# Expert down-projection rewritten to a feature-major product with an evacuation and PE transposes, plus rope-table loads split per column chunk

A Trainium2 kernel in raw Bass, reviewed for correctness before it was run.

## The reference

~~~python
import numpy as np
import jax
import jax.numpy as jnp
def _softmax(x, axis=-1):
    return jax.nn.softmax(x, axis=axis)
def _gelu(x):
    return jax.nn.gelu(x, approximate=True)
def _silu(x):
    return jax.nn.silu(x)
def _sigmoid(x):
    return jax.nn.sigmoid(x)
def _layernorm(x, axis=-1, eps=1e-05):
    m = jnp.mean(x, axis=axis, keepdims=True)
    v = jnp.var(x, axis=axis, keepdims=True)
    return (x - m) / jnp.sqrt(v + eps)
def _scatter_add(tgt, idx, src, axis=0):
    return tgt.at[idx].add(src)
def _segment_sum(src, seg, n):
    return jax.ops.segment_sum(src, seg, n)
kernel_name = 'mk_seq_postln_d1_jaxref_r8_3904c6'
def setup_inputs(seed: int=0):
    np.random.seed(seed)
    _w = jnp.asarray
    def _L0_attn_setup():
        import jax, jax.numpy as jnp
        import numpy as np
        D_MODEL, N_HEADS, BATCH, SEQ = (128, 16, 2, 256)
        def get_freqs(seq, n_dim):
            inv_freq = 1.0 / 10000.0 ** (jnp.arange(0, n_dim, 2, dtype=jnp.float32) / n_dim)
            pos = jnp.arange(seq, dtype=jnp.float32)
            return pos[:, None] * inv_freq[None, :]
        def rope(x, freq):
            cos = jnp.cos(freq)[None, :, None, :]
            sin = jnp.sin(freq)[None, :, None, :]
            x1, x2 = (x[..., ::2], x[..., 1::2])
            r1 = x1 * cos - x2 * sin
            r2 = x1 * sin + x2 * cos
            return jnp.stack([r1, r2], axis=-1).reshape(x.shape)
        key = jax.random.key(seed)
        ks = jax.random.split(key, 5)
        w_scale = 0.01
        return {'x': jax.random.normal(ks[0], (BATCH, SEQ, D_MODEL), dtype=jnp.float32), 'qw': jax.random.normal(ks[1], (D_MODEL, D_MODEL), dtype=jnp.float32) * w_scale, 'kw': jax.random.normal(ks[2], (D_MODEL, D_MODEL), dtype=jnp.float32) * w_scale, 'vw': jax.random.normal(ks[3], (D_MODEL, D_MODEL), dtype=jnp.float32) * w_scale, 'ow': jax.random.normal(ks[4], (D_MODEL, D_MODEL), dtype=jnp.float32) * w_scale}
    _L0_attn_in = _L0_attn_setup()
    def _L0_ffn_setup():
        import jax, jax.numpy as jnp
        import numpy as np
        B, S, D, F, E, K = (4, 256, 128, 512, 4, 2)
        key = jax.random.key(seed)
        k = jax.random.split(key, 6)
        x = jax.random.normal(k[0], (B, S, D), jnp.float32)
        router_w = jax.random.normal(k[1], (D, E), jnp.float32) * D ** (-0.5)
        router_b = jnp.zeros((E,), jnp.float32)
        w1 = jax.random.normal(k[2], (E, D, F), jnp.float32) * 0.02
        w3 = jax.random.normal(k[3], (E, D, F), jnp.float32) * 0.02
        w2 = jax.random.normal(k[4], (E, F, D), jnp.float32) * 0.02
        return {'x': x, 'router_w': router_w, 'router_b': router_b, 'w1': w1, 'w3': w3, 'w2': w2}
    _L0_ffn_in = _L0_ffn_setup()
    _d = {'L0_attn_x': _L0_attn_in['x'], 'L0_attn_qw': _L0_attn_in['qw'], 'L0_attn_kw': _L0_attn_in['kw'], 'L0_attn_vw': _L0_attn_in['vw'], 'L0_attn_ow': _L0_attn_in['ow'], 'L0_ffn_router_w': _L0_ffn_in['router_w'], 'L0_ffn_router_b': _L0_ffn_in['router_b'], 'L0_ffn_w1': _L0_ffn_in['w1'], 'L0_ffn_w3': _L0_ffn_in['w3'], 'L0_ffn_w2': _L0_ffn_in['w2']}
    _x0 = _d['L0_attn_x']
    _d['L0_attn_x'] = jax.random.normal(jax.random.fold_in(jax.random.key(seed), 1), (2, 1024, 128), dtype=_x0.dtype)
    del _x0
    return _d
def reference(L0_attn_x, L0_attn_qw, L0_attn_kw, L0_attn_vw, L0_attn_ow, L0_ffn_router_w, L0_ffn_router_b, L0_ffn_w1, L0_ffn_w3, L0_ffn_w2):
    def _L0_attn_ref(x, qw, kw, vw, ow):
        import jax, jax.numpy as jnp
        import numpy as np
        D_MODEL, N_HEADS, BATCH, SEQ = (128, 16, 2, 256)
        def get_freqs(seq, n_dim):
            inv_freq = 1.0 / 10000.0 ** (jnp.arange(0, n_dim, 2, dtype=jnp.float32) / n_dim)
            pos = jnp.arange(seq, dtype=jnp.float32)
            return pos[:, None] * inv_freq[None, :]
        def rope(x, freq):
            cos = jnp.cos(freq)[None, :, None, :]
            sin = jnp.sin(freq)[None, :, None, :]
            x1, x2 = (x[..., ::2], x[..., 1::2])
            r1 = x1 * cos - x2 * sin
            r2 = x1 * sin + x2 * cos
            return jnp.stack([r1, r2], axis=-1).reshape(x.shape)
        batch, seq, dim = x.shape
        n_heads = N_HEADS
        n_dim = dim // n_heads
        Q = (x @ qw).astype(jnp.float32).reshape(batch, seq, n_heads, n_dim)
        K = (x @ kw).astype(jnp.float32).reshape(batch, seq, n_heads, n_dim)
        V = (x @ vw).astype(jnp.float32).reshape(batch, seq, n_heads, n_dim)
        freq = get_freqs(seq, n_dim)
        Q = rope(Q, freq)
        K = rope(K, freq)
        Q = jnp.transpose(Q, (0, 2, 1, 3))
        K = jnp.transpose(K, (0, 2, 1, 3))
        V = jnp.transpose(V, (0, 2, 1, 3))
        scale = jnp.sqrt(jnp.float32(n_dim))
        score = jnp.einsum('bhqd,bhkd->bhqk', Q, K) / scale
        causal = jnp.tril(jnp.ones((1, 1, seq, seq), dtype=jnp.float32))
        score = score - 10000000000.0 * (1.0 - causal)
        score = score - jnp.max(score, axis=-1, keepdims=True)
        weights = jax.nn.softmax(score, axis=-1)
        attn = jnp.einsum('bhqk,bhkd->bhqd', weights, V)
        merged = jnp.transpose(attn, (0, 2, 1, 3)).reshape(batch, seq, dim)
        return (merged @ ow).astype(x.dtype)
    def _L0_ffn_ref(x, router_w, router_b, w1, w3, w2):
        import jax, jax.numpy as jnp
        import numpy as np
        B, S, D, F, E, K = (4, 256, 128, 512, 4, 2)
        b, s, d = x.shape
        T = b * s
        e = router_w.shape[1]
        xf = x.reshape(T, d)
        logits = xf @ router_w + router_b
        probs = jax.nn.softmax(logits, axis=-1)
        top_p, top_i = jax.lax.top_k(probs, K)
        top_p = top_p / jnp.sum(top_p, axis=-1, keepdims=True)
        gates = jnp.zeros((T, e), xf.dtype).at[jnp.arange(T)[:, None], top_i].add(top_p)
        h = jax.nn.silu(jnp.einsum('td,edf->etf', xf, w1)) * jnp.einsum('td,edf->etf', xf, w3)
        expert_out = jnp.einsum('etf,efd->etd', h, w2)
        out = jnp.einsum('te,etd->td', gates, expert_out)
        return out.reshape(b, s, d)
    x = L0_attn_x
    x = _layernorm(x + _L0_attn_ref(x, L0_attn_qw, L0_attn_kw, L0_attn_vw, L0_attn_ow), axis=-1)
    x = _layernorm(x + _L0_ffn_ref(x, L0_ffn_router_w, L0_ffn_router_b, L0_ffn_w1, L0_ffn_w3, L0_ffn_w2), axis=-1)
    return x
_drawn_inputs = setup_inputs
def setup_inputs(seed=0):
    import zlib
    import numpy as np
    out = dict(_drawn_inputs(seed))
    spreads = {'L0_ffn_router_b': (0.0, 0.8)}
    factors = {'L0_attn_qw': 8.0,
     'L0_attn_kw': 8.0,
     'L0_attn_vw': 8.0,
     'L0_attn_ow': 8.0,
     'L0_ffn_router_w': 8.0,
     'L0_ffn_w1': 6.408,
     'L0_ffn_w3': 6.392,
     'L0_ffn_w2': 6.372}
    for name, (base, spread) in spreads.items():
        noise = np.random.default_rng([zlib.crc32(name.encode()), seed]).standard_normal(out[name].shape)
        drawn = base * np.exp(spread * noise) if base else spread * noise
        out[name] = jnp.asarray(drawn.astype(out[name].dtype))
    for name, factor in factors.items():
        out[name] = (out[name] * factor).astype(out[name].dtype)
    return out
~~~

## The kernel before

This version passed the check below.

Parts that the change does not touch are left out, as marked.

~~~python
from contextlib import ExitStack
import numpy as np
import concourse.bass as bass
from concourse import mybir
F32 = mybir.dt.float32
F32R = mybir.dt.float32r
BF16 = mybir.dt.bfloat16
ALU = mybir.AluOpType
ACT = mybir.ActivationFunctionType
AX = mybir.AxisListType
P = 128
B, S, D = 2, 1024, 128
H = 16
DH = D // H
E, F = 4, 512
T = B * S
EPS = 1e-5
GH = 4
QD = P // GH
NG = H // GH
GROUPS = B * NG
CH = 512
NC = S // CH
CHUNKS = T // CH
TI = CH // P
NB = CH // QD
KT = S // P
QROWS = 3 * DH + 2
KROWS = 3 * DH
MASKED = -1e30
FT = F // P
UNITS = E * FT
S_UNITS = [(0, j, 0) for j in range(CH // QD)]
S_UNITS += [(1, j, half) for j in range(CH // QD, S // QD) for half in range(2)]
T_UNITS = [(c, kt, h) for c in range(NC) for kt in range(TI * (c + 1)) for h in range(GH)]
NS = len(S_UNITS)
NT = len(T_UNITS)
SEG_S = [sum(u[0] == c for u in S_UNITS) for c in range(NC)]
SEG_T = [sum(u[0] == c for u in T_UNITS) for c in range(NC)]
NPV = NT // GH
SB = 3
TB = 3
HB = 4
PB = 3
C_STEPS = 15
C_FROM, C_EVERY = 4, 3
PROJ_FIRST = 6
PROJ_AT = (4, 9, 13)
S_LATE, S_EARLY = 0, 2
MROWS_AT, NORM_AT, MROWS0_AT, NORM0_AT = 5, 12, 21, 27
def stage_plan(with_s, with_t):
# ... lines 52 to 60 left out
    if not with_t:
        for unit in s_units:
# ... lines 63 to 66 left out
            if done_s == SEG_S[0] + 5:
                plan.append(("MROWS", 0))
    for x, ((c, kt, h), ahead) in enumerate(t_units):
        at = T_UNITS.index((c, kt, h)) + NT * ahead
        plan.append(("T", c, kt, h, ahead))
        if not with_s and at >= C_FROM and (at - C_FROM) % C_EVERY == 0 and (at - C_FROM) // C_EVERY < C_STEPS:
            plan.append(("C", (at - C_FROM) // C_EVERY))
        part = min(1, t_work(t_units[S_LATE:x + 1]) / max(1, t_work(t_units[S_LATE:len(t_units) - S_EARLY])))
        while done_s < len(s_units) and s_work(s_units[:done_s + 1]) <= part * s_work(s_units):
            plan.append(("S", *s_units[done_s]))
            done_s += 1
        if h == GH - 1 and with_t and not with_s:
            t = at // GH - 2
            if t >= 0:
                plan.append(("PV", int(t >= TI), t - TI * (t >= TI)))
            if t == TI - 1:
                plan.append(("OCOPY", 0))
        elif h == GH - 1 and with_t:
            if kt >= 1:
                plan.append(("PV", c, kt - 1))
            else:
                before = NC - 1 if ahead else c - 1
                plan.append(("PV", before, TI * (before + 1) - 1))
                plan.append(("OCOPY", before))
        if with_t and at == MROWS_AT:
            plan.append(("MROWS", NC - 1))
        if with_t and at == NORM_AT:
            plan.append(("NORM", NC - 1))
        if with_s and with_t and at == MROWS0_AT:
            plan.append(("MROWS", 0))
        if with_t and at == NORM0_AT:
            plan.append(("NORM", 0))
    assert done_s == len(s_units)
    if not with_s:
        plan += [("PV", NC - 1, KT - 2), ("PV", NC - 1, KT - 1)]
        plan.append(("OCOPY", NC - 1))
        plan.append(("NORM", NC - 1))
    plan.append(("END",))
    uses = iter(range(len(plan)))
    return [(*step, next(uses)) if step[0] in ("MROWS", "NORM") else step for step in plan]
PROLOGUE = stage_plan(True, False)
STEADY = stage_plan(True, True)
LAST = stage_plan(False, True)
SMALL_0 = sum(x[0] in ("MROWS", "NORM") for x in PROLOGUE)
SMALL = sum(x[0] in ("MROWS", "NORM") for x in STEADY)
PIECE = 3 * E * F // (GROUPS - 2)
assert NS % SB == 0 and NT % TB == 0 and NPV % PB == 0
W2_LAG = 3
Y_STEP = FT + W2_LAG
STAT_STEP = Y_STEP + UNITS - FT + 1
VAR_STEP = RSTD_STEP = STAT_STEP + 1
Z_STEP = VAR_STEP + 1
HEAD = Z_STEP + 1 - UNITS
assert C_STEPS <= UNITS and Y_STEP + UNITS > Z_STEP
def transformer_block(nc, x_tok, x_feat, qw, kw, vw, ow, router_w, router_b, w_all,
                      cos_t, sin_t, ident_d, mask_d, tri_d, out):
    nc.disable_value_cache = True
    ctx = ExitStack()
    with ctx:
        def sb(name, shape, dt=F32):
            return ctx.enter_context(nc.sbuf_tensor(name, shape, dt))
        def sem(name):
            return ctx.enter_context(nc.semaphore(name))
        bank = [ctx.enter_context(nc.psum_tensor(f"bank{i}", [P, CH], F32)) for i in range(8)]
        s_bank, t_bank, o_bank, small_bank = bank[0:3], bank[3:6], bank[6], bank[7]
        q_dram = nc.dram_tensor("q_scratch", (B * H, QROWS, S), F32).ap()
        k_dram = nc.dram_tensor("k_scratch", (B * H, QD, S), F32).ap()
        cos_sb, sin_sb = sb("cos_sb", [P, S]), sb("sin_sb", [P, S])
        ident = sb("ident", [P, P])
        mask_f = sb("mask_f", [P, QD])
        ident_b, mask_b = sb("ident_b", [P, P], BF16), sb("mask_b", [P, QD], BF16)
# ... lines 138 to 143 left out
        w_raw = sb("w_raw", [P, PIECE])
        w_hi, w_lo = sb("w_hi", [P, 3 * E * F], F32R), sb("w_lo", [P, 3 * E * F], F32R)
        by_cos, by_sin = sb("by_cos", [P, 2, CH]), sb("by_sin", [P, 2, CH])
        roped = sb("roped", [P, 2, CH])
# ... lines 148 to 150 left out
        v_op = [sb(f"v_op{u}", [P, KT, GH, QD]) for u in range(2)]
        num = sb("num", [P, PB, GH, CH])
        maxima = sb("maxima", [P, 2, S // QD])
        neg_max = [sb(f"neg_max{c}", [P, 2 * CH // QD]) for c in range(NC)]
# ... lines 155 to 158 left out
        v_tok = sb("v_tok", [P, T // P, D])
        mg_w, mg_t, x1_w, x1_tw = (sb(n, [P, CH]) for n in ("mg_w", "mg_t", "x1_w", "x1_tw"))
        resid = sb("resid", [P, CH])
        x1 = xT[:, :].rearrange("p (t d) -> p t d", d=D)
        flat = [q_op[u][:, :, :, :].rearrange("p j h q -> p (j h q)") for u in range(2)]
        x1_hi, x1_lo = flat[0][:, 0:T], flat[0][:, T:2 * T]
        stats, mv = sb("stats", [P, TI, 6]), sb("mv", [P, TI, 2])
        veps, rstd, minus_half = sb("veps", [P, TI]), sb("rstd", [P, TI]), sb("minus_half", [P, TI])
        logits = sb("logits", [P, TI, E])
        gt, ge = sb("gt", [P, TI, E, E]), sb("ge", [P, TI, E, E])
        rank, chosen = sb("rank", [P, TI, E]), sb("chosen", [P, TI, E])
        top, gate_w, second = sb("top", [P, TI]), sb("gate_w", [P, TI, E]), sb("second", [P, TI])
        gates = sb("gates", [P, T // P, E])
        hid_hi, hid_lo = (flat[1][:, i * HB * CH:(i + 1) * HB * CH].rearrange("p (n t) -> p n t", n=HB)
                          for i in range(2))
        hid, silu_sb = num[:, 0, :, :], num[:, 1, 0:2, :]
        y_sb, z_sb = (num[:, 2, i, :].rearrange("p (i d) -> p i d", i=TI) for i in range(2))
        ld_proj, ld_v, ld_tab, ld_res, ld_small = (sem(n) for n in (
            "ld_proj", "ld_v", "ld_tab", "ld_res", "ld_small"))
        ld_x = [sem(f"ld_x{ch}") for ch in range(CHUNKS)]
        ld_w = sem("ld_w")
        zeros_stored = sem("zeros_stored")
        ops_filled = sem("ops_filled")
        q_loaded = [[sem(f"q_loaded{u}{c}") for c in range(NC)] for u in range(2)]
        k_loaded = [[sem(f"k_loaded{u}{c}") for c in range(NC)] for u in range(2)]
        v_laid = [sem(f"v_laid{u}") for u in range(2)]
        rot_ready, proj_ready, turned, roped_ready, hi_ready, lo_ready = (sem(n) for n in (
            "rot_ready", "proj_ready", "turned", "roped_ready", "hi_ready", "lo_ready"))
        hilo_stored = [sem(f"hilo_stored{i}") for i in range(2)]
        v_proj, v_cleared, v_copied = (sem(n) for n in ("v_proj", "v_cleared", "v_copied"))
        s_ready, s_reduced = sem("s_ready"), sem("s_reduced")
        t_ready, t_exped = sem("t_ready"), sem("t_exped")
        masked, pv_done, o_copied = sem("masked"), sem("pv_done"), sem("o_copied")
        max_split, small_ready, small_read = sem("max_split"), sem("small_ready"), sem("small_read")
        rows_loaded = [sem(f"rows_loaded{c}") for c in range(NC)]
        dve_step, dve_turn, pool_turn = sem("dve_step"), sem("dve_turn"), sem("pool_turn")
        w_split, w_hi_done, small_cast = sem("w_split"), sem("w_hi_done"), sem("small_cast")
        c_mg, c_mgt, c_mgs, c_y, c_var, c_rstd, c_x1, c_x1t, c_hi, c_log, c_lo, c_tanh, c_store, c_top = (
            sem(n) for n in ("c_mg", "c_mgt", "c_mgs", "c_y", "c_var", "c_rstd", "c_x1", "c_x1t",
                             "c_hi", "c_log", "c_lo", "c_tanh", "c_store", "c_top"))
        c_done, c_x1s = sem("c_done"), sem("c_x1s")
        f_ab, f_silu, f_hid, f_hi, f_lo, f_y = (sem(n) for n in (
            "f_ab", "f_silu", "f_hid", "f_hi", "f_lo", "f_y"))
        f_w2 = sem("f_w2")
        c_step, f_step = sem("c_step"), sem("f_step")
        f_var, f_rstd, f_z = sem("f_var"), sem("f_rstd"), sem("f_z")
        out_stored = sem("out_stored")
        block = ctx.enter_context(nc.Block())
        @block.sync
        def _(sp):
            sp.sem_inc(out_stored, 16)
            for w, i in ((qw, 0), (kw, 2)):
                sp.dma_start(wqk[:, i, :], w).then_inc(ld_proj, 16)
            for ch in range(CHUNKS):
                sp.dma_start(xT[:, ch * CH:(ch + 1) * CH], x_feat[:, ch * CH:(ch + 1) * CH]).then_inc(ld_x[ch], 16)
                if ch == 0:
                    sp.dma_start(cos_sb[:, :], cos_t).then_inc(ld_tab, 16)
                    sp.dma_start(sin_sb[:, :], sin_t).then_inc(ld_tab, 16)
                    sp.dma_start(wv[:, :], vw).then_inc(ld_v, 16)
            for dst, src in ((ident[:, :], ident_d), (mask_f[:, :], mask_d)):
                sp.dma_start(dst, src).then_inc(ld_small, 16)
            sp.wait_ge(ops_filled, 1)
            sp.dma_start(q_dram[:, KROWS:QROWS, :],
                         flat[0][0:B * H * 2, 0:S].bitcast(F32))\
                .then_inc(zeros_stored, 16)
            sp.wait_ge(ops_filled, 2)
            for b in range(B):
                sp.dma_start(k_dram[b * H:(b + 1) * H, KROWS:QD, :], k_op[0][:, :].bitcast(F32))\
                    .then_inc(zeros_stored, 16)
            def load_q(n, u, c):
                for h in range(GH):
                    sp.dma_start(q_op[u][h * QD:h * QD + QROWS, c * NB:(c + 1) * NB, h, :].bitcast(F32),
                                 q_dram[bass.ds(n * GH + h, 1), :, c * CH:(c + 1) * CH]
# ... lines 232 to 236 left out
            def store(n):
                ch, is_k = divmod(n, 2)
                b, c = divmod(ch, NC)
                cols = slice(c * CH, (c + 1) * CH)
                heads = slice(b * H, (b + 1) * H)
                dram = k_dram if is_k else q_dram
                hi_at, lo_at = ((0, 2), 1) if is_k else ((0, 1), 2)
                sp.wait_ge(hi_ready, n + 1)
                for r in hi_at:
                    sp.dma_start(dram[heads, r * DH:(r + 1) * DH, cols],
                                 rope_hi[:, n % 2, :])\
                        .then_inc(hilo_stored[n % 2], 16)
                sp.wait_ge(lo_ready, n + 1)
                sp.dma_start(dram[heads, lo_at * DH:(lo_at + 1) * DH, cols],
                             rope_lo[:, n % 2, :])\
                    .then_inc(hilo_stored[n % 2], 16)
# ... lines 253 to 272 left out
            for dst, src in ((wo[:, :], ow), (rw[:, :], router_w),
                             (tri[:, :, :], tri_d), (rb[:, :], router_b.partition_broadcast(P))):
                sp.dma_start(dst, src).then_inc(ld_small, 16)
            sp.dma_start(x_res[:, :, :], x_tok.rearrange("(t p) d -> p t d", p=P)).then_inc(ld_res, 16)
            def stage(plan, s, u, small, load=False):
                n = s - 1
# ... lines 279 to 315 left out
        def _(pool):
            for credit in (w_split,):
                pool.sem_inc(credit, 1)
            pool.memset(flat[0].bitcast(F32), 0.0).then_inc(ops_filled, 1)
            pool.memset(k_op[0][:, :].bitcast(F32), 1.0).then_inc(ops_filled, 1)
# ... lines 321 to 333 left out
            def stage(plan, n, u, split=False):
                for step in plan:
                    if plan is STEADY and step == ("T", 1, 1, 0, 0):
                        pool.wait_ge(pv_done, PB + NPV * n)
                        lay_v((n + 1) % NG, (n + 1) // NG, u)
# ... lines 339 to 369 left out
            def experts(ch, n):
                if 1 <= n <= UNITS:
                    m = n - 1
                    pool.wait_ge(f_hi, ch * UNITS + m + 1)
                    pool.wait_ge(f_w2, ch * UNITS + m + 1)
                    pool.tensor_tensor(hid_lo[:, m % HB, :], hid[:, m % HB, :], hid_hi[:, m % HB, :].bitcast(F32),
                                       ALU.subtract).then_inc(f_lo, 1)
                if n == RSTD_STEP:
                    pool.wait_ge(f_var, ch + 1)
# ... lines 379 to 392 left out
        def _(act):
            for credit in (c_hi, c_mgs, c_store, o_copied):
                act.sem_inc(credit, 1)
            act.wait_ge(ld_proj, 32)
            for i in (0, 2):
                pair = wqk[:, i, :].rearrange("p (n two) -> p n two", two=2)
                turn = wqk[:, i + 1, :].rearrange("p (n two) -> p n two", two=2)
                act.activation(turn[:, :, 0], pair[:, :, 1], ACT.Copy, scale=-1.0)
                act.activation(turn[:, :, 1], pair[:, :, 0], ACT.Copy).then_inc(rot_ready, 1)
            for n in range(2 * CHUNKS):
                if n == 4:
                    act.wait_ge(ld_small, 16 * 2)
                    act.activation(ident_b[:, :], ident[:, :], ACT.Copy).then_inc(small_cast, 1)
                    act.activation(mask_b[:, :], mask_f[:, :], ACT.Copy).then_inc(small_cast, 1)
                if n % 2 == 1:
                    ch = n // 2
                    act.wait_ge(v_proj, ch + 1)
                    act.activation(v_tok[:, ch * TI:(ch + 1) * TI, :].rearrange("p k d -> p (k d)"),
                                   bank[3][:, :], ACT.Copy).then_inc(v_copied, 1)
                act.wait_ge(roped_ready, n + 1)
                if n >= 2:
                    act.wait_ge(hilo_stored[n % 2], 3 * 16 * (n // 2))
                act.activation(rope_hi[:, n % 2, :].bitcast(F32R), roped[:, n % 2, :], ACT.Copy)\
                    .then_inc(hi_ready, 1)
            act.sem_inc(t_exped, TB)
            def stage(plan, n, split=False):
                scale = float(DH) ** -0.5
                for step in plan:
                    if split and step == ("T", 0, 0, 0, 1):
                        act.wait_ge(ld_w, (n + 1) * 16)
                        act.activation(w_hi[:, bass.ds(n * PIECE, PIECE)], w_raw[:, :], ACT.Copy)\
                            .then_inc(w_hi_done, 1)
                    if step[0] == "T":
# ... lines 426 to 430 left out
                        if h == 0:
                            act.wait_ge(pv_done, NPV * n + t + 1)
                        act.activation(num[:, t % PB, h, off:CH], t_bank[k % TB][:, off:CH], ACT.Exp, scale=scale)\
                            .then_inc(t_exped, 1)
                    if step[0] == "OCOPY":
                        c = step[1]
                        act.wait_ge(pv_done, PB + NPV * n + (TI if c == 0 else NPV))
                        act.wait_ge(small_ready, SMALL_0 + SMALL * n + (2 if c == NC - 1 else 0))
                        act.activation(o_sb[c][:, :], o_bank[:, :], ACT.Copy).then_inc(o_copied, 1)
                    if step[0] == "C":
                        between(0, 0, 0, step[1], first=True)
# ... lines 442 to 446 left out
            def between(ch, b, c, r, first=False):
                turns = bank[0] if first else bank[7]
                if r == 0:
                    act.wait_ge(small_read, SMALL_0 + (GROUPS - first) * SMALL)
                    act.wait_ge(c_mgt, 1 + ch)
                    act.activation(mg_w[:, :].rearrange("p (i g r) -> p i g r", i=TI, g=NG),
                                   merged[:, bass.ds(b * NG + 1, NG), bass.ds(c * TI, TI), :]
                                   .rearrange("p g i r -> p i g r"), ACT.Copy).then_inc(c_mg, 1)
                if r == 1:
                    act.wait_ge(c_mgt, 1 + ch + 1)
                    act.wait_ge(c_y, 1 + ch)
                    act.activation(mg_t[:, :], turns[:, :], ACT.Copy).then_inc(c_mgs, 1)
                if r == 7:
                    act.wait_ge(c_x1t, 1 + ch + 1)
                    act.activation(x1_hi[:, bass.ds(ch * CH, CH)], turns[:, :], ACT.Copy).then_inc(c_hi, 1)
                if r == 8:
                    act.wait_ge(c_log, 1 + ch)
                    act.wait_ge(c_lo, 1 + ch + 1)
                    act.activation(x1_tw[:, :], turns[:, :], ACT.Copy).then_inc(c_x1s, 1)
                if r == 9:
                    act.wait_ge(c_x1, 1 + ch + 1)
                    act.activation(x1[:, bass.ds(ch * TI, TI), :].rearrange("p i d -> p (i d)"), x1_w[:, :], ACT.Copy)\
                        .then_inc(c_store, 1)
                if r == 12:
                    act.wait_ge(c_top, 1 + ch + 1)
                    act.wait_ge(c_done, ch * 2 + 1)
                    act.activation(gate_w[:, :, :], logits[:, :, :], ACT.Tanh).then_inc(c_tanh, 1)
            def experts_hi(ch, n):
                if 1 <= n <= UNITS:
                    m = n - 1
                    act.wait_ge(f_hid, ch * UNITS + m + 1 + 2)
                    act.wait_ge(f_w2, ch * UNITS + m + 1)
                    act.activation(hid_hi[:, m % HB, :], hid[:, m % HB, :], ACT.Copy).then_inc(f_hi, 1)
            def experts_silu(ch, n):
                if n < UNITS:
                    act.wait_ge(f_ab, ch * UNITS + n + 1)
                    act.wait_ge(f_hid, ch * UNITS + n + 1)
                    act.activation(silu_sb[:, n % 2, :], bank[2 * (n % 2)][:, :], ACT.Silu).then_inc(f_silu, 1)
            stage(LAST, GROUPS - 1)
            for n in range(HEAD):
                experts_hi(0, n)
                experts_silu(0, n)
            with act.Fori(0, CHUNKS - 1) as i:
                for n in range(HEAD, HEAD + UNITS):
                    experts_hi(i, n)
                    if n >= UNITS:
                        experts_hi(i + 1, n - UNITS)
                    between(i + 1, (i + 1) // NC, (i + 1) % NC, n - HEAD)
                    experts_silu(i, n)
                    if n >= UNITS:
                        experts_silu(i + 1, n - UNITS)
            for n in range(HEAD, Z_STEP + 1):
                experts_hi(CHUNKS - 1, n)
                experts_silu(CHUNKS - 1, n)
        @block.vector
        def _(dve):
            for credit in (c_lo, c_done, c_x1, c_top, f_y, f_z):
                dve.sem_inc(credit, 1)
            dve.sem_inc(f_y, 1)
            steps = [0]
            def step_done(ins, looped=None):
                steps[0] += 1
                ins.then_inc(dve_step, 1)
                dve.wait_ge(dve_step, steps[0])
            dve.sem_inc(s_reduced, SB)
            dve.sem_inc(f_hid, 2)
            dve.sem_inc(f_lo, HB)
            for u in range(2):
                dve.memset(v_op[u][:, :, :, :], 0.0).then_inc(v_cleared, 1)
            dve.wait_ge(v_cleared, 2)
            for u in range(2):
                dve.memset(v_op[u][:, :, :, DH:DH + 1], 1.0).then_inc(v_cleared, 1)
            dve.wait_ge(ld_tab, 32)
            def split_rope(n):
                dve.wait_ge(hi_ready, n + 1)
                if n >= 2:
                    dve.wait_ge(hilo_stored[n % 2], 3 * 16 * (n // 2))
                dve.tensor_tensor(rope_lo[:, n % 2, :].bitcast(F32R), roped[:, n % 2, :], rope_hi[:, n % 2, :],
                                  ALU.subtract).then_inc(lo_ready, 1)
            def rotate(n):
                if n < 2 * CHUNKS:
                    c = n // 2 % NC
                    cols = slice(c * CH, (c + 1) * CH)
                    pair = 4 + 2 * (n % 2)
                    dve.wait_ge(proj_ready, n + 1)
                    if n >= 2:
                        dve.wait_ge(roped_ready, n - 1)
                    dve.tensor_tensor(by_cos[:, n % 2, :], bank[pair][:, :], cos_sb[:, cols], ALU.mult)
                    dve.tensor_tensor(by_sin[:, n % 2, :], bank[pair + 1][:, :], sin_sb[:, cols], ALU.mult)\
                        .then_inc(turned, 1)
                if n >= 1:
                    split_rope(n - 1)
            for n in range(PROJ_FIRST):
                rotate(n)
            def split_max(s, c, chain):
                m = CH // QD
                js = slice(c * m, (c + 1) * m)
                top_m = maxima[:, 0, js]
                dve.wait_ge(s_reduced, SB + NS * s + sum(SEG_S[:c + 1]))
                if c > 0:
# ... lines 547 to 553 left out
            def stage(plan, s, chain, small):
                done = 0
                for step in plan:
# ... lines 557 to 577 left out
                    if step[0] == "NORM":
                        _, c, use = step
                        slot = s - 1 if c == NC - 1 and use < SMALL - 1 else s
                        view = small_bank[:, :].rearrange("p (i h r) -> p i h r", i=TI, h=GH)
                        dve.wait_ge(small_ready, small + use + 1)
# ... lines 583 to 604 left out
            def variance(step_sem, chain, var_sem):
                for i in range(TI):
                    dve.wait_ge(step_sem, chain + (i + 1))
                    dve.sem_inc(dve_turn, 1)
                    dve.bn_aggr(mv[:, i, :], stats[:, i, :]).then_inc(step_sem, 1)
                dve.wait_ge(step_sem, chain + 2 * TI)
# ... lines 611 to 615 left out
            def between(ch, r, first=False):
                C_CHAIN = 1 + 2 * TI + 12
                turns = bank[0] if first else bank[7]
                def then(ins, k):
                    ins.then_inc(c_step, 1)
# ... lines 621 to 665 left out
                    dve.wait_ge(c_tanh, ch + 1)
                    dve.tensor_scalar(gate_w[:, :, :], gate_w[:, :, :], 0.5, 0.5, ALU.mult, ALU.add)\
                        .then_inc(c_done, 1)
                    dve.wait_ge(c_done, 1 + 2 * ch + 1)
                    dve.tensor_tensor(gates[:, bass.ds(ch * TI, TI), :], gate_w[:, :, :], chosen[:, :, :],
                                      ALU.mult).then_inc(c_done, 1)
                    dve.wait_ge(c_done, 1 + 2 * ch + 2)
            def experts(ch, n):
                if n < UNITS:
                    dve.wait_ge(f_silu, ch * UNITS + n + 1)
                    dve.wait_ge(f_lo, ch * UNITS + n + 1)
                    dve.tensor_tensor(hid[:, n % HB, :], bank[2 * (n % 2) + 1][:, :], silu_sb[:, n % 2, :],
                                      ALU.mult).then_inc(f_hid, 1)
                if n >= Y_STEP and (n - Y_STEP) % FT == 0 and n < Y_STEP + UNITS:
                    e = (n - Y_STEP) // FT
                    dve.wait_ge(f_w2, ch * UNITS + (FT * (e + 1) + HB))
                    dve.wait_ge(f_y, 2 + ch * E + e)
                    if e == 0:
                        dve.wait_ge(f_z, ch + 1)
                        dve.wait_ge(c_store, 1 + ch + 1)
                    for i in range(TI):
                        before = y_sb[:, i, :] if e else \
                            x1[:, bass.ds(ch * TI + i, 1), :].rearrange("p i d -> p (i d)")
                        ins = dve.scalar_tensor_tensor(
                            y_sb[:, i, :], bank[4 + e % 2][:, i * D:(i + 1) * D],
                            gates[:, bass.ds(ch * TI + i, 1), e:e + 1].rearrange("p i e -> p (i e)"),
                            before, ALU.mult, ALU.add)
                    ins.then_inc(f_y, 1)
                if n == STAT_STEP:
                    dve.wait_ge(f_y, 2 + ch * E + E)
                    statistics(lambda i: y_sb[:, i, :], f_step)
                if n == VAR_STEP:
                    variance(f_step, ch * (2 * TI), f_var)
                if n == Z_STEP:
                    dve.wait_ge(out_stored, ch * 16 + 16)
                    dve.wait_ge(f_rstd, ch + 1)
                    normalise(lambda i: y_sb[:, i, :], lambda i: z_sb[:, i, :], f_z)
            dve.wait_ge(ld_small, 16 * 6)
            dve.wait_ge(ld_res, 16)
            stage(LAST, GROUPS, last_base, SMALL_0 + (GROUPS - 1) * SMALL)
            for n in range(HEAD):
                experts(0, n)
            with dve.Fori(0, CHUNKS - 1) as i:
                for n in range(HEAD, HEAD + UNITS):
                    if n >= UNITS:
# ... lines 711 to 716 left out
        def _(pe):
            for credit in (c_mgt, c_y, c_log, c_x1t):
                pe.sem_inc(credit, 1)
            pe.wait_ge(rot_ready, 2)
            def project(n):
# ... lines 722 to 726 left out
                for turn in range(2):
                    ins = pe.matmul(bank[4 + 2 * (n % 2) + turn][:, :], wqk[:, 2 * is_k + turn, :],
                                    xT[:, ch * CH:(ch + 1) * CH], start=True, stop=True)
                ins.then_inc(proj_ready, 1)
                if not is_k:
                    if ch == 0:
                        pe.wait_ge(ld_v, 16)
                    else:
                        pe.wait_ge(v_copied, ch)
                    for i in range(TI):
                        ins = pe.matmul(bank[3][:, i * D:(i + 1) * D],
                                        xT[:, ch * CH + i * P:ch * CH + (i + 1) * P], wv[:, :], start=True, stop=True)
                    ins.then_inc(v_proj, 1)
            for n in range(PROJ_FIRST):
                project(n)
            pe.wait_ge(ld_small, 16 * 2)
            pe.wait_ge(small_cast, 2)
            pe.sem_inc(pv_done, PB)
            def stage(plan, s, u, turn_u, turn_v, small):
                n = s - 1
# ... lines 747 to 752 left out
                for step in plan:
                    if step[0] == "S":
# ... lines 755 to 767 left out
                        ins.then_inc(s_ready, 1)
                    if step[0] == "P" and step[1] < 2 * CHUNKS:
                        project(step[1])
                    if step[0] == "P" and step[1] == 2 * CHUNKS:
                        pe.wait_ge(turned, 2 * CHUNKS)
                        pe.wait_ge(v_copied, CHUNKS)
# ... lines 774 to 784 left out
                    if step[0] == "PV":
# ... lines 786 to 794 left out
                        for h in range(GH):
                            ins = pe.matmul(o_bank[h * QD:(h + 1) * QD, off:CH], v_op[v][:, kt, h, :],
                                            num[:, t % PB, h, off:CH], start=kt == 0, stop=kt == TI * (c + 1) - 1,
                                            tile_position=(0, h * QD))
                        ins.then_inc(pv_done, 1)
                    if step[0] == "MROWS":
# ... lines 801 to 803 left out
                        pe.wait_ge(small_read, small + use)
                        pe.transpose(small_bank[0:2 * CH // QD, 0:P], neg_max[c][:, :], ident[:, :])\
                            .then_inc(small_ready, 1)
                    if step[0] == "NORM":
# ... lines 808 to 811 left out
                        for i in range(TI):
                            ins = pe.transpose(small_bank[:, i * P:(i + 1) * P], o_sb[c][:, i * P:(i + 1) * P],
                                               ident[:, :])
                        ins.then_inc(small_ready, 1)
                    if step[0] == "C":
# ... lines 817 to 823 left out
            def between(ch, r, first=False):
                turns = bank[0] if first else bank[7]
                if r == 0:
                    pe.wait_ge(c_mg, ch + 1)
                    pe.wait_ge(c_top, 1 + ch)
                    for i in range(TI):
                        ins = pe.transpose(turns[:, i * P:(i + 1) * P], mg_w[:, i * P:(i + 1) * P], ident[:, :])
                    ins.then_inc(c_mgt, 1)
                if r == 1:
# ... lines 833 to 837 left out
                if r == 6:
                    pe.wait_ge(c_x1, 1 + ch + 1)
                    for i in range(TI):
                        ins = pe.transpose(turns[:, i * P:(i + 1) * P], x1_w[:, i * P:(i + 1) * P], ident[:, :])
                    ins.then_inc(c_x1t, 1)
                if r == 8:
# ... lines 844 to 848 left out
            def experts(ch, n):
                if n < UNITS:
                    if n == 0:
                        pe.wait_ge(c_lo, 1 + ch + 1)
                    pe.wait_ge(f_hid, ch * UNITS + n + 1)
                    for w in range(2):
                        at = slice(w * E * F + n * P, w * E * F + (n + 1) * P)
                        for k, (ws, xs) in enumerate(((w_hi, x1_hi), (w_hi, x1_lo), (w_lo, x1_hi))):
                            ins = pe.matmul(bank[2 * (n % 2) + w][:, :], ws[:, at], xs[:, bass.ds(ch * CH, CH)],
                                            start=k == 0, stop=k == 2)
                    ins.then_inc(f_ab, 1)
                if W2_LAG <= n < UNITS + W2_LAG:
                    m = n - W2_LAG
                    e, f = divmod(m, FT)
                    if f == 0:
                        pe.wait_ge(f_y, ch * E + e + 1)
                    pe.wait_ge(f_lo, ch * UNITS + m + 1 + HB)
                    at = slice(2 * E * F + m * P, 2 * E * F + (m + 1) * P)
                    for i in range(TI):
                        for k, (ws, hs) in enumerate(((w_hi, hid_hi), (w_lo, hid_hi), (w_hi, hid_lo))):
                            ins = pe.matmul(bank[4 + e % 2][:, i * D:(i + 1) * D],
                                            hs[:, m % HB, i * P:(i + 1) * P], ws[:, at],
                                            start=f == 0 and i == 0 and k == 0,
                                            stop=f == FT - 1 and i == TI - 1 and k == 2)
                    ins.then_inc(f_w2, 1)
            pe.wait_ge(s_reduced, SB + NS * GROUPS)
            pe.wait_ge(w_split, 1 + GROUPS - 2)
            pe.wait_ge(ld_small, 16 * 6)
            stage(LAST, GROUPS, 0, 0, GROUPS // 2, SMALL_0 + (GROUPS - 1) * SMALL)
            pe.wait_ge(c_top, 2)
            pe.sem_inc(f_w2, HB)
            for n in range(HEAD):
                experts(0, n)
            pe.wait_ge(small_read, SMALL_0 + GROUPS * SMALL)
            with pe.Fori(0, CHUNKS - 1) as i:
                for n in range(HEAD, HEAD + UNITS):
                    if n >= UNITS:
                        experts(i + 1, n - UNITS)
                    experts(i, n)
                    between(i + 1, n - HEAD)
            for n in range(HEAD, Z_STEP + 1):
                experts(CHUNKS - 1, n)
def kernel(**inputs):
    import concourse.bacc as bacc
    from concourse.bass_utils import run_bass_kernel_spmd
    x = np.ascontiguousarray(inputs["L0_attn_x"])
    tokens = x.reshape(T, D)
    w1 = inputs["L0_ffn_w1"].transpose(1, 0, 2).reshape(D, E * F)
    w3 = inputs["L0_ffn_w3"].transpose(1, 0, 2).reshape(D, E * F)
    w2 = inputs["L0_ffn_w2"].reshape(E * FT, P, D).transpose(1, 0, 2).reshape(P, E * F)
    inv_freq = np.float32(1.0) / np.float32(10000.0) ** (np.arange(0, DH, 2, dtype=np.float32) / np.float32(DH))
    freq = (np.arange(S, dtype=np.float32)[:, None] * inv_freq[None, :]).astype(np.float32)
    row = (np.arange(D) % DH) // 2
    arrays = {
# ... lines 903 to 905 left out
        "w_all": np.concatenate([w1, w3, w2], axis=1),
        "cos_t": np.cos(freq).T[row], "sin_t": np.sin(freq).T[row],
        "ident": np.eye(P, dtype=np.float32),
        "mask": np.where(np.arange(QD)[None, :] > (np.arange(P) % QD)[:, None], np.float32(MASKED), np.float32(0)),
        "tri": np.broadcast_to(np.stack([np.triu(np.ones((E, E), np.float32), 1).ravel(),
# ... lines 911 to 914 left out
    args = [nc.dram_tensor(f"in_{n}", a.shape, mybir.dt.from_np(a.dtype), kind="ExternalInput").ap()
            for n, a in arrays.items()]
    out = nc.dram_tensor("out_tokens", (T, D), F32, kind="ExternalOutput").ap()
# ... lines 918 to 921 left out
~~~

## The change

The second expert matmul now keeps the w2 block stationary and streams all 512 tokens, so each hidden unit costs three wide matmuls instead of twelve narrow ones. The result comes out as [feature, token]. ScalarE copies it to SBUF, TensorE turns it back into bank 6, and VectorE does the gated accumulation from there. The cos and sin tables are loaded in two column chunks with a semaphore each, so the first rotation can start before the whole table has landed.

~~~diff
--- before.py
+++ after.py
@@ -111,9 +111,10 @@
 SMALL = sum(x[0] in ("MROWS", "NORM") for x in STEADY)
 PIECE = 3 * E * F // (GROUPS - 2)
 assert NS % SB == 0 and NT % TB == 0 and NPV % PB == 0
 W2_LAG = 3
-Y_STEP = FT + W2_LAG
+EO_STEP = FT - 1 + W2_LAG
+TR_STEP = Y_STEP = EO_STEP + 1
 STAT_STEP = Y_STEP + UNITS - FT + 1
 VAR_STEP = RSTD_STEP = STAT_STEP + 1
 Z_STEP = VAR_STEP + 1
 HEAD = Z_STEP + 1 - UNITS
@@ -170,12 +171,12 @@
         top, gate_w, second = sb("top", [P, TI]), sb("gate_w", [P, TI, E]), sb("second", [P, TI])
         gates = sb("gates", [P, T // P, E])
         hid_hi, hid_lo = (flat[1][:, i * HB * CH:(i + 1) * HB * CH].rearrange("p (n t) -> p n t", n=HB)
                           for i in range(2))
-        hid, silu_sb = num[:, 0, :, :], num[:, 1, 0:2, :]
+        hid, silu_sb, eo_sb = num[:, 0, :, :], num[:, 1, 0:2, :], num[:, 1, 2:4, :]
         y_sb, z_sb = (num[:, 2, i, :].rearrange("p (i d) -> p i d", i=TI) for i in range(2))
-        ld_proj, ld_v, ld_tab, ld_res, ld_small = (sem(n) for n in (
-            "ld_proj", "ld_v", "ld_tab", "ld_res", "ld_small"))
+        ld_proj, ld_v, ld_res, ld_small = (sem(n) for n in ("ld_proj", "ld_v", "ld_res", "ld_small"))
+        ld_tab = [sem(f"ld_tab{c}") for c in range(NC)]
         ld_x = [sem(f"ld_x{ch}") for ch in range(CHUNKS)]
         ld_w = sem("ld_w")
         zeros_stored = sem("zeros_stored")
         ops_filled = sem("ops_filled")
@@ -196,10 +197,10 @@
         c_mg, c_mgt, c_mgs, c_y, c_var, c_rstd, c_x1, c_x1t, c_hi, c_log, c_lo, c_tanh, c_store, c_top = (
             sem(n) for n in ("c_mg", "c_mgt", "c_mgs", "c_y", "c_var", "c_rstd", "c_x1", "c_x1t",
                              "c_hi", "c_log", "c_lo", "c_tanh", "c_store", "c_top"))
         c_done, c_x1s = sem("c_done"), sem("c_x1s")
-        f_ab, f_silu, f_hid, f_hi, f_lo, f_y = (sem(n) for n in (
-            "f_ab", "f_silu", "f_hid", "f_hi", "f_lo", "f_y"))
+        f_ab, f_silu, f_hid, f_hi, f_lo, f_eo, f_tr, f_y = (sem(n) for n in (
+            "f_ab", "f_silu", "f_hid", "f_hi", "f_lo", "f_eo", "f_tr", "f_y"))
         f_w2 = sem("f_w2")
         c_step, f_step = sem("c_step"), sem("f_step")
         f_var, f_rstd, f_z = sem("f_var"), sem("f_rstd"), sem("f_z")
         out_stored = sem("out_stored")
@@ -210,11 +211,13 @@
             for w, i in ((qw, 0), (kw, 2)):
                 sp.dma_start(wqk[:, i, :], w).then_inc(ld_proj, 16)
             for ch in range(CHUNKS):
                 sp.dma_start(xT[:, ch * CH:(ch + 1) * CH], x_feat[:, ch * CH:(ch + 1) * CH]).then_inc(ld_x[ch], 16)
+                if ch < NC:
+                    cols = slice(ch * CH, (ch + 1) * CH)
+                    sp.dma_start(cos_sb[:, cols], cos_t[:, cols]).then_inc(ld_tab[ch], 16)
+                    sp.dma_start(sin_sb[:, cols], sin_t[:, cols]).then_inc(ld_tab[ch], 16)
                 if ch == 0:
-                    sp.dma_start(cos_sb[:, :], cos_t).then_inc(ld_tab, 16)
-                    sp.dma_start(sin_sb[:, :], sin_t).then_inc(ld_tab, 16)
                     sp.dma_start(wv[:, :], vw).then_inc(ld_v, 16)
             for dst, src in ((ident[:, :], ident_d), (mask_f[:, :], mask_d)):
                 sp.dma_start(dst, src).then_inc(ld_small, 16)
             sp.wait_ge(ops_filled, 1)
@@ -481,9 +484,15 @@
                 if n < UNITS:
                     act.wait_ge(f_ab, ch * UNITS + n + 1)
                     act.wait_ge(f_hid, ch * UNITS + n + 1)
                     act.activation(silu_sb[:, n % 2, :], bank[2 * (n % 2)][:, :], ACT.Silu).then_inc(f_silu, 1)
+                if n >= EO_STEP and (n - EO_STEP) % FT == 0 and n < EO_STEP + UNITS:
+                    e = (n - EO_STEP) // FT
+                    act.wait_ge(f_w2, ch * UNITS + (FT * (e + 1) + HB))
+                    act.wait_ge(f_tr, ch * E + e + 1)
+                    act.activation(eo_sb[:, e % 2, :], bank[4 + e % 2][:, :], ACT.Copy).then_inc(f_eo, 1)
             stage(LAST, GROUPS - 1)
+            act.sem_inc(f_eo, 2)
             for n in range(HEAD):
                 experts_hi(0, n)
                 experts_silu(0, n)
             with act.Fori(0, CHUNKS - 1) as i:
@@ -501,9 +510,8 @@
         @block.vector
         def _(dve):
             for credit in (c_lo, c_done, c_x1, c_top, f_y, f_z):
                 dve.sem_inc(credit, 1)
-            dve.sem_inc(f_y, 1)
             steps = [0]
             def step_done(ins, looped=None):
                 steps[0] += 1
                 ins.then_inc(dve_step, 1)
@@ -515,9 +523,8 @@
                 dve.memset(v_op[u][:, :, :, :], 0.0).then_inc(v_cleared, 1)
             dve.wait_ge(v_cleared, 2)
             for u in range(2):
                 dve.memset(v_op[u][:, :, :, DH:DH + 1], 1.0).then_inc(v_cleared, 1)
-            dve.wait_ge(ld_tab, 32)
             def split_rope(n):
                 dve.wait_ge(hi_ready, n + 1)
                 if n >= 2:
                     dve.wait_ge(hilo_stored[n % 2], 3 * 16 * (n // 2))
@@ -527,8 +534,10 @@
                 if n < 2 * CHUNKS:
                     c = n // 2 % NC
                     cols = slice(c * CH, (c + 1) * CH)
                     pair = 4 + 2 * (n % 2)
+                    if n in (0, 2):
+                        dve.wait_ge(ld_tab[n // 2], 32)
                     dve.wait_ge(proj_ready, n + 1)
                     if n >= 2:
                         dve.wait_ge(roped_ready, n - 1)
                     dve.tensor_tensor(by_cos[:, n % 2, :], bank[pair][:, :], cos_sb[:, cols], ALU.mult)
@@ -677,23 +686,23 @@
                     dve.tensor_tensor(hid[:, n % HB, :], bank[2 * (n % 2) + 1][:, :], silu_sb[:, n % 2, :],
                                       ALU.mult).then_inc(f_hid, 1)
                 if n >= Y_STEP and (n - Y_STEP) % FT == 0 and n < Y_STEP + UNITS:
                     e = (n - Y_STEP) // FT
-                    dve.wait_ge(f_w2, ch * UNITS + (FT * (e + 1) + HB))
-                    dve.wait_ge(f_y, 2 + ch * E + e)
+                    dve.wait_ge(f_tr, ch * E + e + 1 + 2)
+                    dve.wait_ge(f_y, 1 + ch * E + e)
                     if e == 0:
                         dve.wait_ge(f_z, ch + 1)
                         dve.wait_ge(c_store, 1 + ch + 1)
                     for i in range(TI):
                         before = y_sb[:, i, :] if e else \
                             x1[:, bass.ds(ch * TI + i, 1), :].rearrange("p i d -> p (i d)")
                         ins = dve.scalar_tensor_tensor(
-                            y_sb[:, i, :], bank[4 + e % 2][:, i * D:(i + 1) * D],
+                            y_sb[:, i, :], bank[6][:, i * D:(i + 1) * D],
                             gates[:, bass.ds(ch * TI + i, 1), e:e + 1].rearrange("p i e -> p (i e)"),
                             before, ALU.mult, ALU.add)
                     ins.then_inc(f_y, 1)
                 if n == STAT_STEP:
-                    dve.wait_ge(f_y, 2 + ch * E + E)
+                    dve.wait_ge(f_y, 1 + ch * E + E)
                     statistics(lambda i: y_sb[:, i, :], f_step)
                 if n == VAR_STEP:
                     variance(f_step, ch * (2 * TI), f_var)
                 if n == Z_STEP:
@@ -860,24 +869,30 @@
                 if W2_LAG <= n < UNITS + W2_LAG:
                     m = n - W2_LAG
                     e, f = divmod(m, FT)
                     if f == 0:
-                        pe.wait_ge(f_y, ch * E + e + 1)
+                        pe.wait_ge(f_eo, ch * E + e + 1)
                     pe.wait_ge(f_lo, ch * UNITS + m + 1 + HB)
                     at = slice(2 * E * F + m * P, 2 * E * F + (m + 1) * P)
+                    for k, (ws, hs) in enumerate(((w_hi, hid_hi), (w_hi, hid_lo), (w_lo, hid_hi))):
+                        ins = pe.matmul(bank[4 + e % 2][:, :], ws[:, at], hs[:, m % HB, :],
+                                        start=f == 0 and k == 0, stop=f == FT - 1 and k == 2)
+                    ins.then_inc(f_w2, 1)
+                if n >= TR_STEP and (n - TR_STEP) % FT == 0 and n < TR_STEP + UNITS:
+                    e = (n - TR_STEP) // FT
+                    pe.wait_ge(f_eo, ch * E + e + 1 + 2)
+                    pe.wait_ge(f_y, 1 + ch * E + e)
                     for i in range(TI):
-                        for k, (ws, hs) in enumerate(((w_hi, hid_hi), (w_lo, hid_hi), (w_hi, hid_lo))):
-                            ins = pe.matmul(bank[4 + e % 2][:, i * D:(i + 1) * D],
-                                            hs[:, m % HB, i * P:(i + 1) * P], ws[:, at],
-                                            start=f == 0 and i == 0 and k == 0,
-                                            stop=f == FT - 1 and i == TI - 1 and k == 2)
-                    ins.then_inc(f_w2, 1)
+                        ins = pe.transpose(bank[6][:, i * P:(i + 1) * P], eo_sb[:, e % 2, i * P:(i + 1) * P],
+                                           ident[:, :])
+                    ins.then_inc(f_tr, 1)
             pe.wait_ge(s_reduced, SB + NS * GROUPS)
             pe.wait_ge(w_split, 1 + GROUPS - 2)
             pe.wait_ge(ld_small, 16 * 6)
             stage(LAST, GROUPS, 0, 0, GROUPS // 2, SMALL_0 + (GROUPS - 1) * SMALL)
             pe.wait_ge(c_top, 2)
             pe.sem_inc(f_w2, HB)
+            pe.sem_inc(f_tr, 2)
             for n in range(HEAD):
                 experts(0, n)
             pe.wait_ge(small_read, SMALL_0 + GROUPS * SMALL)
             with pe.Fori(0, CHUNKS - 1) as i:
~~~

## The check

The check is the build for the chip, then a run in the instruction-level simulator with its race detector on. The run must end, and the outputs must be finite and agree with the reference within bounds. The ways it can end:

A. it passes
B. a data race: two accesses to the same memory (SBUF, PSUM or DRAM) that nothing orders, a PSUM bank conflict among them
C. a semaphore race: a wait that different increments can meet, or an increment or clear that is not ordered with a wait and can change what the wait sees
D. deadlock or hang: instructions wait on each other for ever, whether the build finds the cycle, the simulator stops, or the run times out
E. NaN or inf turns up in an output or on the way
F. wrong values: finite, but they differ from the reference by more than the check allows
G. a read of memory that was never written or still holds another tile's data, or an access out of bounds
H. the build refuses the kernel: no space, an operand or instruction that the hardware rules do not allow, or a check of the builder such as low-precision accumulation
I. the chip stops the program with an error

## The review, before the run

Constants: FT=4, UNITS=16, W2_LAG=3. EO_STEP is 6, and TR_STEP and Y_STEP are 7. STAT, VAR, Z and HEAD stay 20, 21, 22 and 7. Write g = ch*4+e.

**Algebra.** `hid` is [f, token] and `ws[:, at]` is [f, d], so the new matmul gives [d, token] over one whole bank of 512 fp32. `start` is set only at f=0, k=0, and one chain fills the bank. The three hi/lo products are the same set. Transposing each 128-column block gives [token, d], which matches `bank[6][:, i * D:(i + 1) * D]` and the per-token `gates`. `eo_sb` and `ident` are both fp32, as in the existing transposes of `mg_w`. The up-projection already streams 512 float32r columns.

**Banks 4 and 5.** PE writes and ACT reads.
- ACT waits `f_w2 >= 16ch + 4(e+1) + 4`. With the credit HB=4 this means the expert's last matmul is done.
- PE reuses the bank after `f_eo >= g+1`. With credit 2, copies 0..g-2 are done, and g-2 is the previous user of the same parity. E is even, so parity holds across chunks.
- The older exp reads of these banks precede PE's own PV steps.

**eo_sb.** It is `num[:, 1, 2:4]`, disjoint from `silu_sb`, `hid`, `y_sb` and `z_sb`. ACT waits `f_tr >= g+1`, so transposes up to g-2 are done. PE waits `f_eo >= g+3`, so copy g is done. The old PV reads of `num` precede PE's f_w2 increments.

**Bank 6.** This was `o_bank`.
- The first transpose needs `f_eo >= 3`, which follows ACT's last OCOPY.
- VectorE waits `f_tr >= g+3`, so transpose g is done.
- PE waits `f_y >= 1+g`. With the credit reduced to 1, reads 0..g-1 are done.
- The visible parts of `between` use only `turns`, which is bank 0 or 7. The waits on c_mgs, c_x1, c_x1s and c_top fit the hidden projection and logits living there too.

**f_y rebasing.** VectorE's two visible waits moved from base 2 to base 1. STAT waits 1+4ch+4, which is exact.

**Trip counts.** Copies fall at n=6, 10, 14, 18 and transposes at n=7, 11, 15, 19. Copy 6 of chunk 0 is in the head. For later chunks it is at n=22 of the preceding trip, as n-UNITS=6. The tail runs to 22. Each of f_eo, f_tr and f_y therefore advances four per chunk, in order, from one engine.

**Deadlock.** This place deserves the least trust, since ACT now blocks at step n on PE step n.
- At n=18 the copy of (i,3) needs W2 unit 15. That needs `hid_lo` 15, made from ACT's step 16. PE's earlier work in that step, for chunk i+1, needs only hid 0 from step 16.
- At n=22, unit 3 of chunk i+1 needs step-20 products.
- At n=14, PE must have finished its r=6 wait on c_x1. ACT's own r=7, earlier in step 14, already requires that.
- At n=19, PE first starts unit 0 of chunk i+1 and needs only copy (i,2). It then transposes (i,3), whose copy is ACT step 18.
- At n=15, VectorE waits for a transpose issued before PE's r=8, and its copy is at ACT step 14.
- In the head, the f_eo credit follows ACT's LAST stage and the f_tr credit follows PE's. Neither LAST stage waits on them.

No cycle appears.

**Rope tables.** n=0,1 use c=0 and n=2,3 use c=1. The waits at n=0 and n=2 on `ld_tab[n // 2]` for 32 cover both DMAs of that chunk. Later n are covered by VectorE's program order. The four slices cover both tables.

**Resources and numerics.** There is no new SBUF or PSUM allocation and only three more semaphores. The fp32 copy and transpose do not round, and only the accumulation order changes.

Residual doubt lies in the omitted lines: a hidden user of bank 6, of f_y or of the old `ld_tab`.

Chances: A 91, B 2, C 1, D 3, E 0.5, F 1, G 0.5, H 1, I 0.

Forecast: A.

## The result

The version passed the check.

## Which parts matter

Each of these was run through the same check:

- the change without its part at lines 485 to 505 (from `stage(LAST, GROUPS - 1)`) of the kernel before: deadlocked ("DeadlockException: Deadlock detected! / simulate(): machine quiescent with 5 timeline(s) still parked — deadlock: /   core 0 I-10350: parked on SemWait { wait: SyncWait { sync_type: semaphore, id: 181, ant_name: Some("f_z"), wait_mode: sem_ge_reg, wait_value: None, wait_reg: Some("SP_tmp_550") }, receive_overhead_ns: 0 }")
- the change without its part at lines 695 to 880 (from `dve.wait_ge(f_y, 2 + ch * E + E)`) of the kernel before: deadlocked ("DeadlockException: Deadlock detected! / simulate(): machine quiescent with 6 timeline(s) still parked — deadlock: /   core 0 I-10617: parked on SemWait { wait: SyncWait { sync_type: semaphore, id: 181, ant_name: Some("f_z"), wait_mode: sem_ge_reg, wait_value: None, wait_reg: Some("SP_tmp_550") }, receive_overhead_ns: 0 }")

## Why

The run passed, race detector included. The new path is a chain PE → ScalarE → PE → VectorE. Reuse of each shared buffer in it is guarded by a count that moves four per chunk. Write g = ch*4 + e.

**Banks 4 and 5.** ScalarE copies a bank only after `act.wait_ge(f_w2, ch * UNITS + (FT * (e + 1) + HB))`. With the credit of 4, the expert's four hidden units are then complete. PE starts a new product after `pe.wait_ge(f_eo, ch * E + e + 1)`. With the credit of 2, copies 0..g-2 are then done, and g-2 is the last user of the same bank. E is even, so `e % 2` alternates across chunk boundaries too.

**`eo_sb`.** PE reads a half after `f_eo >= g+3`, so copy g is done. ScalarE rewrites it after `f_tr >= g+1`, so transposes 0..g-2 are done. It occupies `num[:, 1, 2:4, :]`, beside `silu_sb` in `num[:, 1, 0:2, :]`.

**Bank 6.** This is a single buffer, which is why the spare `f_y` credit went away. With one credit, `pe.wait_ge(f_y, 1 + ch * E + e)` means reads 0..g-1 are finished. Two credits with that wait would let PE write bank 6 during read g-1 (not run alone). VectorE's `f_tr >= g+3` means transpose group g is complete.

**Progress.** In PE order, unit 0's wait on `f_eo` is at n=3. In ScalarE order, copy 0 is at n=6 and needs units 0 to 3. The initial credit breaks that circle. At n=19 PE starts unit 0 of chunk i+1 before transposing expert 3 of chunk i. That start needs copies of chunk i only through expert 2, made at ScalarE's n=14. The transpose needs the n=18 copy, which needs unit 15 from PE's n=18. Each of these waits therefore points backwards.

**What the runs with parts left out show.**
- Without the part at 485 to 505, the `f_eo` credit is missing and the second `f_y` credit stays. PE's first `f_eo >= 1`, at n=3 in the head, cannot be met. If the copy code stayed, it sits later in ScalarE's order and waits for PE's units 0 to 3. If it also went, nothing increments `f_eo`. Both readings give the deadlock seen.
- Without the part at 695 to 880, PE never increments `f_tr`. ScalarE's first copy, at n=6 in the head, waits for `f_tr >= 1`. VectorE's first accumulation, at n=7, waits for `f_tr >= 3`, and it sits behind that step's wait for `f_silu >= 8`, which ScalarE meets after that copy. PE's unit 4, at n=7, waits for `f_y >= 2`, where only the credit of 1 exists.

In both runs the timeline printed is parked on `f_z`, which VectorE raises, apart from its starting credit, through the `normalise` call at Z_STEP. That is the downstream end of the stall.

A smaller slip would be enough. If only `dve.wait_ge(f_y, 2 + ch * E + E)` had kept its base, chunk 0 would wait for 6 with 5 available. VectorE makes the next increment itself, later in its order (not run).

**Layout and numerics.** The product is [feature, token]. Each 128-column transpose gives the [token, feature] block that `gates` scales per partition. `start` is set once per bank and expert, so one accumulation chain owns the bank.

**Rope tables.** Rotations 0 and 1 use column chunk 0, and 2 and 3 use chunk 1. `dve.wait_ge(ld_tab[n // 2], 32)` covers both loads of a chunk, and VectorE's program order covers later rotations.

**Not settled.** No run isolates the rope split, a single credit or the `f_y` base. The hand-over of the banks from the attention stage rests partly on lines left out.

## On a chip

The pass does not show whether the new path is faster on a chip. The Trainium skill's PSUM page says an increment on a sequencer instruction is not a completion signal; the code does not show what `act.sem_inc(f_eo, 2)` becomes, so the hand-over of banks 4 and 5 should rest on the earlier waits before the PV steps, which are partly in lines left out.

## The review in hindsight

The forecast of A was right. Two steps decided it. One turned each wait into "which copies or transposes are done", for example "With credit 2, copies 0..g-2 are done, and g-2 is the previous user of the same parity". The other was the walk through n=14, 15, 18, 19, 22 and the head, which ended in "No cycle appears". Placing the deadlock as the point of least trust was apt, because both runs with a part left out deadlocked. The review also worked out, under bank 6, which reads the single credit of `f_y` leaves finished. No real flaw shows in the counts. The rope claim agrees with the pass but was not tested by itself.

## What to carry to other kernels

When a stage is inserted between a producer and a consumer, write each new wait as "which uses are finished" after subtracting the initial credit, and, where use g waits for g+1 before it overwrites a buffer, check that the credit equals the number of buffers. Then place each wait and its increment in the program order of each engine, across the loop boundary as well. Credits, waits and increments form one unit: both runs here that kept only some of them deadlocked, and the printed stuck wait was on a semaphore further down the chain.
